# A change to a kernel

A Trainium2 kernel in Tile. Each change is traced through the code before it is run; then its result is given, and at the end why.

## The inputs

From the reference program:

~~~python
kernel_name = 'mk_seq_preln_d2_jaxref_r4_2d83eb'
~~~

The reference program's inputs, by name, type and shape:

~~~text
L0_attn_x: float32 [2, 1024, 512]
L0_attn_Wq: float32 [16, 512, 32]
L0_attn_bq: float32 [16, 32]
L0_attn_Wk: float32 [16, 512, 32]
L0_attn_bk: float32 [16, 32]
L0_attn_Wv: float32 [16, 512, 32]
L0_attn_bv: float32 [16, 32]
L0_attn_Wo: float32 [512, 512]
L0_attn_bo: float32 [512]
L0_ffn_gate_w: float32 [32, 512]
L0_ffn_w_gate_proj: float32 [32, 192, 512]
L0_ffn_w_up_proj: float32 [32, 192, 512]
L0_ffn_w_down_proj: float32 [32, 512, 192]
L1_attn_w_in: float32 [2048, 512]
L1_attn_w_param: float32 [2064, 512]
L1_attn_w_out: float32 [512, 1024]
L1_ffn_lut: float32 [16]
L1_ffn_gate_idx: int32 [1376, 512]
L1_ffn_up_idx: int32 [1376, 512]
L1_ffn_down_idx: int32 [512, 1376]
~~~

## The kernel

This version passes the check below. Parts that the changes do not touch are left out, as marked.

~~~python
from contextlib import ExitStack
from itertools import chain, islice
import concourse.bass as bass
import concourse.tile as tile
from concourse import mybir
from concourse._compat import with_exitstack
F32 = mybir.dt.float32
I32 = mybir.dt.int32
U32 = mybir.dt.uint32
BF16 = mybir.dt.bfloat16
AF = mybir.ActivationFunctionType
ALU = mybir.AluOpType
AX = mybir.AxisListType
PSUM = bass.MemoryType.PSUM
DRAM = bass.MemoryType.DRAM
P = 128
B, T, D = 2, 1024, 512
NT = B * T
NBLK = NT // P
NCC = D // P
# ... lines 21 to 25 left out
E, I, TOPK = 32, 192, 8
NPAIR = E // 2
NHC = 2 * I // P
TT = 512
# ... lines 30 to 34 left out
ROW = D + 1 + E
SH, SD, CT = 16, 64, 8
NHP = SH // 2
NCH = 8
ST = 128
NST = T // ST
NSEQ = ST // 64
SCH = ST // CT
FI, NLUT = 1376, 16
NFC = (FI + P - 1) // P
FTAIL = FI - (NFC - 1) * P
def _moments(nc, g, x_sb, blk, mv):
    stats = g["small"].tile([P, 6], F32, tag="ln_st", name="ln_st")
    nc.vector.bn_stats(stats, x_sb[:, blk, :])
    nc.vector.bn_aggr(mv, stats)
def _norms(nc, g, x_sb, blocks):
    n = len(blocks)
    mv = g["small"].tile([P, n, 2], F32, tag="ln_mv", name="ln_mv")
    for i, blk in enumerate(blocks):
        _moments(nc, g, x_sb, blk, mv[:, i, :])
    rstd = g["small"].tile([P, n], F32, tag="ln_rs", name="ln_rs")
    nc.scalar.activation(rstd, mv[:, :, 1], AF.Sqrt, bias=g["eps"])
    return mv, rstd
def _normed(nc, x_sb, i, blk, norms, pool, row):
    mv, rstd = norms
    xn = pool.tile([P, row[1]], F32, tag=row[0], name="ln_xn")[:, :D]
    nc.vector.tensor_scalar(
        xn, x_sb[:, blk, :], mv[:, i, 0:1], rstd[:, i : i + 1], ALU.subtract, ALU.mult
    )
    return xn
def _turn(nc, g, xn, blk, xnT, psum, tag):
    pt = psum.tile([P, NCC, P], F32, tag=tag, name="ln_pt")
    for cc in range(NCC):
        nc.tensor.transpose(pt[:, cc, :], xn[:, cc * P : (cc + 1) * P], g["ident"])
    nc.scalar.copy(xnT[:, :, blk * P : (blk + 1) * P], pt)
def _layer_norm(nc, g, x_sb, blocks, xnT, pool, psum, tag):
    norms = _norms(nc, g, x_sb, blocks)
    nc.vector.reciprocal(norms[1], norms[1])
    for i, blk in enumerate(blocks):
        xn = _normed(nc, x_sb, i, blk, norms, pool, ("ln_xn", D))
        _turn(nc, g, xn, blk, xnT, psum, tag)
class _Router:
    def __init__(self, tc, g, x_sb, a, pool, rows, acc, kept, left, ready):
        nc = tc.nc
        self.tc, self.g, self.x_sb, self.kept = tc, g, x_sb, kept
        self.pool, self.rows, self.acc, self.left, self.ready = pool, rows, acc, left, ready
        self.sent = [[[] for _ in range(TOPK)] for _ in range(B)]
# ... lines 82 to 87 left out
        self.before = pool.tile([P, P], F32, tag="before", name="before")
# ... lines 89 to 99 left out
        self.first = pool.tile([P, E], I32, tag="first", name="first")
        nc.gpsimd.iota(self.first, pattern=[[CAP, E]], base=1, channel_multiplier=0)
        self.last = pool.tile([P, E], I32, tag="last", name="last")
        nc.gpsimd.iota(self.last, pattern=[[CAP, E]], base=CAP, channel_multiplier=0)
        self.room = pool.tile([P, E], F32, tag="room", name="room")
    def count(self, more):
        s = self.pool.tile([P, E], F32, tag="earlier", name="earlier", bufs=3)
        if self.earlier is None:
            self.tc.nc.vector.tensor_copy(s, more)
        else:
            self.tc.nc.vector.tensor_tensor(s, self.earlier, more, ALU.add)
# ... lines 111 to 115 left out
    def second(self, bank):
        nc = self.tc.nc
        nc.vector.tensor_scalar(
            self.room, self.total(bank), -1.0, float(CAP), ALU.mult, ALU.add
        )
        nc.vector.tensor_scalar(self.room, self.room, float(BACK), None, ALU.min)
        self.earlier = None
    def route(self, blocks, wk, row_of, bank, apart=False):
# ... lines 124 to 128 left out
        mv = g["small"].tile([P, n, 2], F32, tag="ln_mv", name="ln_mv")
        for i, blk in enumerate(blocks):
            _moments(nc, g, x_sb, blk, mv[:, i, :])
            if apart and i + 1 < n:
                yield
        for to in (self.acc[0], self.kept):
# ... lines 135 to 138 left out
        rstd = g["small"].tile([P, n], F32, tag="ln_rs", name="ln_rs")
        nc.scalar.activation(rstd, mv[:, :, 1], AF.Sqrt, bias=g["eps"])
        yield
        nc.vector.reciprocal(rstd, rstd)
        xr = []
        logits = wk.tile([P, n, E], F32, tag="logits", name="logits")
        for i, blk in enumerate(blocks):
            row = row_of(blk)
            xr.append(row)
            nc.vector.tensor_scalar(
                row[:, :D], x_sb[:, blk, :], mv[:, i, 0:1], rstd[:, i : i + 1],
# ... lines 150 to 153 left out
        xT = []
        for row in xr:
# ... lines 156 to 158 left out
            xT.append(wk.tile([P, NCC, P], F32, tag="rt_xT", name="rt_xT", bufs=n))
            nc.scalar.copy(xT[-1], pt)
            yield
        pl = bank("l", [P, n, E])
        for i in range(n):
            for cc in range(NCC):
                nc.tensor.matmul(
                    pl[:, i, :], lhsT=xT[i][:, cc, :],
# ... lines 167 to 181 left out
        for i in range(n):
            more = self.earlier is not None
            nc.tensor.matmul(
                pp[:, i, :], lhsT=self.before, rhs=chosen[:, i, :], start=True, stop=not more
            )
            if more:
# ... lines 188 to 195 left out
        if behind:
            nc.vector.tensor_tensor(valid, pp, each(self.room), ALU.is_lt)
            nc.vector.tensor_tensor(valid, valid, chosen, ALU.mult)
            nc.vector.tensor_tensor(key, each(self.last), pp, ALU.subtract)
        else:
            nc.vector.scalar_tensor_tensor(valid, pp, float(CAP), chosen, ALU.is_lt, ALU.mult)
            nc.vector.tensor_tensor(key, pp, each(self.first), ALU.add)
# ... lines 203 to 221 left out
        nc.vector.reciprocal(den, den)
# ... lines 223 to 235 left out
    def send(self, routed, places, after=None):
        tc = self.tc
        blocks, xr, idx = routed
        for k in places:
            for i, blk in enumerate(blocks):
# ... lines 241 to 256 left out
    def finish(self, bank):
        nc = self.tc.nc
        more = self.pool.tile([P, E], F32, tag="more", name="more")
        nc.vector.tensor_tensor(more, self.total(bank), self.room, ALU.subtract)
        most = self.pool.tile([P, 1], F32, tag="most", name="most")
        nc.vector.tensor_reduce(most, more, AX.X, ALU.max)
# ... lines 263 to 267 left out
def _attention(tc, g, x_sb, a, router, gates, load_gates, make_experts):
    nc = tc.nc
    rows, acc, ready = router.rows, router.acc, router.ready
    with ExitStack() as ctx:
        wp = ctx.enter_context(tc.tile_pool(name="at_w", bufs=1, side="right"))
        ps_f = ctx.enter_context(tc.tile_pool(name="at_ps_f", bufs=2, space=PSUM))
# ... lines 274 to 276 left out
        wk = inner.enter_context(tc.tile_pool(name="at_wk", bufs=2))
        pp = inner.enter_context(tc.tile_pool(name="at_p", bufs=1))
        rp = inner.enter_context(tc.tile_pool(name="at_row", bufs=4))
        ps_s = inner.enter_context(tc.tile_pool(name="at_ps_s", bufs=4, space=PSUM))
# ... lines 281 to 290 left out
        def load_qk(n):
# ... lines 292 to 295 left out
            for t, c in zip(w[n], (0, 2 * I)):
# ... lines 297 to 309 left out
        for i in range(2):
            nc.scalar.dma_start(out=bvo[:, i, :], in_=a["bvo"][i].partition_broadcast(P))
# ... lines 312 to 316 left out
        def clear():
            for n in range(E * CAPB):
                yield rows[1 + n * P : 1 + (n + 1) * P, :], blank
            for n in range(NBLK + 1):
                yield acc[1][n * P : (n + 1) * P, :], blank[:, :D]
            yield acc[0][NT : NT + P, :], blank[:, :D]
        clearing = clear()
        def clear_some(n, after):
            for dst, src in islice(clearing, n):
                t = nc.sync.dma_start(out=dst, in_=src)
# ... lines 327 to 342 left out
        def normalise(b):
            for grp in range(TBLK // 4):
                blocks = range(b * TBLK + grp * 4, b * TBLK + grp * 4 + 4)
                norms = _norms(nc, g, x_sb, blocks)
                yield
                nc.vector.reciprocal(norms[1], norms[1])
                before = None
                for i, blk in enumerate(blocks):
                    xn = _normed(nc, x_sb, i, blk, norms, rp, ("row", ROW))
                    if before:
                        _turn(nc, g, *before, xnT, ps_f, "f")
                    before = xn, blk % TBLK
# ... lines 355 to 383 left out
        def project_qk(i):
            b, gi = divmod(i, NG)
# ... lines 386 to 388 left out
            for hf in range(2):
                tok = slice(hf * 512, (hf + 1) * 512)
                for s, (dst, wn) in enumerate(((q, "wq"), (k, "wk"))):
# ... lines 392 to 400 left out
                    for j in range(4):
                        r, to = j * DH, (j % 2) * 2 * DH
                        o = dst[to : to + DH, j // 2, tok]
# ... lines 404 to 417 left out
        room = 4
# ... lines 419 to 421 left out
        ):
            k0 = 0
            while k0 <= tb:
                if not room:
                    units.append([])
                    room = 4
                k1 = min(tb + 1, k0 + room)
                units[-1].append((tb, pr, k0, k1))
                room -= k1 - k0
                k0 = k1
        def maxima(i, psum, tag):
            q, k = qa[i % 2], ka[i % 2]
            mx = mxs[i] = g["small"].tile(
# ... lines 435 to 438 left out
            for unit in units:
                sp = [psum.tile([P, 512], F32, tag=tag, name="sp") for _ in range(2)]
                at = []
                c0 = 0
                for tb, pr, k0, k1 in unit:
# ... lines 444 to 455 left out
                for hh in range(2):
                    for (tb, pr, k0, k1), (c0, c1) in zip(unit, at):
# ... lines 458 to 492 left out
        division = iter(())
        def finish(i, qt, y):
# ... lines 495 to 503 left out
            sm = g["small"].tile([P, 16], F32, tag="sm", name="sm", bufs=2)
            nc.sync.dma_start(out=sm, in_=sums.rearrange("j (c f) -> (j c) f", f=16))
            yield
            nc.vector.reciprocal(sm, sm)
            nc.sync.dma_start(out=inv.rearrange("j (c f) -> (j c) f", f=16), in_=sm)
            rb = wk.tile([P, 2, 512], F32, tag="rb", name="rb", bufs=1)
            for j in range(4):
                r = (0, 96)[j % 2]
                nc.sync.dma_start(
                    out=rb[r : r + DH, j // 2, :], in_=inv[j].partition_broadcast(DH)
# ... lines 514 to 521 left out
        def scores(i, qt, kb):
# ... lines 523 to 525 left out
            for j in range(4):
                half = slice((j % 2) * 64, (j % 2) * 64 + 64)
                st = ps_s.tile([P, 512], F32, tag="s", name="st")
                nc.tensor.matmul(
                    st[:, c0:],
# ... lines 531 to 541 left out
                e = nc.scalar.activation(pT[:, c0:], st[:, c0:], AF.Exp)
# ... lines 543 to 579 left out
        def run(steps):
            for _ in steps:
                pass
        def route_first():
# ... lines 584 to 588 left out
            def routing():
                for blk in range(0, TBLK, 2):
                    while blk > 2 * len(sent) + 2:
                        yield
                    routed = yield from router.route([blk, blk + 1], wk, row_of, bank)
                    ready.append(router.send(routed, range(TOPK)))
                    yield
            def sending():
                for _ in range(TBLK // 2):
                    while not ready:
                        yield
                    yield from ready.pop(0)
                    sent.append(True)
            return routing(), sending()
        def route_last(y):
            experts = make_experts()
            psum = ctx.enter_context(tc.tile_pool(name="rt_ps", bufs=1, space=PSUM))
            router.mask = None
            experts.banks = {"g": (psum, "g", 3), "t": (psum, "t", 2), "o": (ps_f, "f", 2)}
            def bank(tag, shape):
                if tag == "t":
                    return psum.tile(shape, F32, tag="t", name="rt_t", bufs=2)
                return psum.tile(shape, F32, tag="p", name="rt_" + tag)
# ... lines 612 to 619 left out
            for i, blocks in enumerate(parts):
# ... lines 621 to 623 left out
            def go(r, n=1):
                for _ in range(n):
                    done = advance(routes[r])
                    if done:
                        routed[r] = done[0]
                        run(router.send(routed[r], range(places[r])))
            work = experts.ahead()
            next(work)
            router.second(bank)
# ... lines 633 to 654 left out
        def first_groups():
# ... lines 656 to 659 left out
            for u, _ in enumerate(maxima(0, ps_s, "s")):
# ... lines 661 to 665 left out
        def group(i, beside, sending):
            b, gi = divmod(i, NG)
# ... lines 668 to 670 left out
            more = maxima(i + 1, ps_f, "f") if follows else iter(())
            y = None
            blocks = [(qt, kb) for qt in range(2) for kb in range(4 * qt + 4)]
            made = []
            def one(n):
                nonlocal y
                qt, kb = blocks[n]
                if kb == 0:
                    y = [ps_y.tile([P, 512], F32, tag="y", name="y") for _ in range(2)]
                values(i, qt, kb, made[n], y)
            for n in range(0, len(blocks), 2):
                if n:
                    next(more, None)
                ps, e = scores(i, *blocks[n])
                made.append(ps)
                next(more, None)
                made.append(scores(i, *blocks[n + 1])[0])
                clear_some(8, e)
                if n not in (0, 2):
                    next(more, None)
                elif n == 0:
                    next(more, None)
# ... lines 693 to 698 left out
                if n in (4, 6):
                    next(more, None)
# ... lines 701 to 704 left out
                for _ in range(3):
                    next(sending, None)
            ahead = project_qk(i + 2) if i + 2 < ngr else iter(())
            if i + 2 == NG:
                run(beside)
            run(more)
            first, second = (fold(i + 1, hf) if follows else iter(()) for hf in range(2))
            next(first, None)
            next(ahead, None)
            run(first)
            next(second, None)
            one(len(blocks) - 1)
            for _ in range(2):
                next(ahead, None)
            run(second)
            run(ahead)
            next(division, None)
        ngr = B * NG
        ordered = {getattr(mybir.EngineType, n) for n in ("PE", "DVE", "Activation")}
        with tc.manual_schedule(engines=ordered):
            first_groups()
            beside, sending = iter(()), iter(())
            for i in range(ngr):
# ... lines 728 to 737 left out
                if i == NG - 1:
                    out = project_out(0, yT[0])
                    for _ in range(4):
# ... lines 741 to 745 left out
            for _ in sending:
# ... lines 747 to 751 left out
        with tc.manual_schedule(engines=ordered):
            return route_last(y)
def _look_up(tc, g, a, pool, lut, ffn_w):
# ... lines 755 to 757 left out
    for src, dst in (("gidx", "wg"), ("uidx", "wu")):
        for cc in range(NCC):
            for hf in range(2):
                cols = slice(hf * half, (hf + 1) * half)
                pieces.append((P, half, a[src][:, cc, cols], ffn_w[dst][:, cc, cols]))
    for fc in range(NFC - 1):
        pieces.append((P, D, a["didx"][:, fc, :], ffn_w["wd"][:, fc, :]))
    pieces.append((FTAIL, D, a["didx_tail"], ffn_w["wd_tail"]))
    def load(n, width, src, dst):
        idx = pool.tile([P, half], I32, tag="idx", name="idx", bufs=2)[:n, :width]
        nc.sync.dma_start(out=idx, in_=src)
        return idx
    def shorten(idx, n, width, src, dst):
# ... lines 771 to 773 left out
    idx = load(*pieces[0])
    yield
    short = shorten(idx, *pieces[0])
    for i, (n, width, src, dst) in enumerate(pieces):
        more = pieces[i + 1 : i + 2]
        acc = pool.tile([P, half], F32, tag="acc", name="acc", bufs=2)[:n, :width]
        for k in range(NLUT):
            if k == 0:
                nc.vector.tensor_scalar(
                    acc, short, float(k), lut[:n, k : k + 1], ALU.is_equal, ALU.mult
                )
            else:
                hit = pool.tile([P, half], BF16, tag="hit", name="hit", bufs=2)[:n, :width]
                nc.vector.tensor_scalar(hit, short, float(k), None, ALU.is_equal)
                nc.vector.scalar_tensor_tensor(
                    acc, hit, lut[:n, k : k + 1], acc, ALU.mult, ALU.add
                )
            if k == 1 and more:
                idx = load(*more[0])
            if k == NLUT - 2 and more:
                ahead = shorten(idx, *more[0])
            if k == NLUT - 1:
                nc.sync.dma_start(out=dst, in_=acc)
            yield
        if more:
            short = ahead
def _expert_gates(tc, a, loaded):
    nc = tc.nc
    HB = P // 2
    def load(e, pool, bufs):
        wgu = pool.tile([P, NCC, 2 * I], F32, tag="wgu", name="wgu", bufs=bufs)
        m, t = ((0, P), (HB, 0))[e % 2]
        for s, n in enumerate(("wg", "wu")):
            src = a[n][e // 2]
            c = e % 2 * I
            nc.sync.dma_start(
                out=wgu[:, :, s * P : (s + 1) * P], in_=src[:, :, c + m : c + m + P]
            )
            nc.sync.dma_start(
                out=wgu[:, :, 2 * P + s * HB : 2 * P + (s + 1) * HB],
                in_=src[:, :, c + t : c + t + HB],
            )
        loaded[e] = wgu
    return load
class _Experts:
    def __init__(self, tc, g, a, router, pools, gates, load_gates, loaded):
        self.tc, self.g, self.a, self.router = tc, g, a, router
        self.wk, self.dw = pools
# ... lines 822 to 828 left out
        self.xg, self.wds, self.turned, self.made = {}, {}, {}, {}
# ... lines 830 to 832 left out
        pool, tag, bufs = self.banks[kind]
# ... lines 834 to 838 left out
    def load_rows(self, p):
# ... lines 840 to 854 left out
        tc.declare_no_dep(
            got.ins, group="sent", keep=[s.ins for s in needed],
            reason="the others bring no row of this part",
# ... lines 858 to 860 left out
    def load_weights(self, n):
# ... lines 862 to 866 left out
        HB = P // 2
# ... lines 868 to 893 left out
    def gates(self, p, m):
        nc = self.tc.nc
        HB = P // 2
# ... lines 897 to 905 left out
        if m == 0:
# ... lines 907 to 909 left out
            self.made[p] = hT, hU, s
            self.first = nc.scalar.activation(s[:, :cols], pg, AF.Silu)
        elif m == 1:
            hT, hU, s = self.made[p]
            nc.vector.tensor_tensor(hT[:, :cols], s[:, :cols], pg, ALU.mult)
        else:
            hU = self.made[p][1]
            s = self.wk.tile([P, most], F32, tag="s", name="s", bufs=3)
            nc.scalar.activation(s[HB:, :cols], pg[:HB], AF.Silu)
# ... lines 919 to 922 left out
    def down(self, p):
# ... lines 924 to 926 left out
        HB, HD = P // 2, D // 2
        n = self.blocks(p)
        hT, hU, _ = self.made[p]
        wd, (_, tok, rw) = self.wds[self.order[p][0]], self.turned[p]
# ... lines 931 to 934 left out
        sums = [(j, o) for j, o, _, _ in pieces]
# ... lines 936 to 940 left out
        for j, o, cols, _ in pieces:
# ... lines 942 to 950 left out
        for j, o in sums:
# ... lines 952 to 955 left out
            nc.gpsimd.indirect_dma_start(
                out=self.router.acc[to][:, :],
# ... lines 958 to 961 left out
    def part(self, p):
# ... lines 963 to 978 left out
    def ahead(self):
# ... lines 980 to 1002 left out
    def rest(self, sends, fetch):
        tc, a = self.tc, self.a
        nc = tc.nc
        with ExitStack() as ctx:
            def pool(name, bufs, space=None):
                kw = {} if space is None else {"space": space}
                return ctx.enter_context(
                    tc.tile_pool(name=name, bufs=bufs, reuse_waits="tile", **kw)
# ... lines 1011 to 1019 left out
            def send(k):
                for routed, places in sends:
                    if places == [k]:
                        for _ in self.router.send(routed, places, self.first):
                            pass
# ... lines 1025 to 1030 left out
            for p in range(2, len(self.order)):
                n, back = self.order[p]
                for i, _ in enumerate(self.part(p)):
                    if i == 0 and not back and n + 1 < TOPK:
                        send(n + 1)
                    if p > 4:
                        for _ in range(1 + back + (i < 1 + (not back))):
                            next(look_up, None)
                if back and n >= TOPK:
                    got = next(fetch, None)
                    if got:
                        _after(tc, got, self.first)
            self.down(len(self.order) - 1)
            for _ in chain(look_up, fetch):
                pass
def _left_over(tc, g, kept, a, left, acc):
    nc = tc.nc
    with ExitStack() as ctx:
        wp = ctx.enter_context(tc.tile_pool(name="ex_w", bufs=1))
        wk = ctx.enter_context(tc.tile_pool(name="ex_wk", bufs=1))
# ... lines 1051 to 1068 left out
        for tt in range(NTT):
            blocks = range(TT // P)
            tok = slice(tt * TT, (tt + 1) * TT)
# ... lines 1072 to 1074 left out
            nc.sync.dma_start(out=sums, in_=acc[tok, :].rearrange("(n p) d -> p n d", p=P))
            xnT = wk.tile([P, NCC, TT], F32, tag="xnT", name="xnT")
            norms = _norms(nc, g, x, blocks)
            nc.vector.reciprocal(norms[1], norms[1])
            for i, blk in enumerate(blocks):
                xn = _normed(nc, x, i, blk, norms, wk, ("ln_xn", D))
                _turn(nc, g, xn, i, xnT, ps_o, "o")
            for pair in range(NPAIR):
                w = {}
                for n, m in (("wg", 2 * I), ("wu", 2 * I), ("wd", D)):
# ... lines 1085 to 1088 left out
                nc.scalar.dma_start(out=rw[:, 0, :], in_=e0.partition_broadcast(P))
                nc.scalar.dma_start(out=rw[: P // 2, 1, :], in_=e0.partition_broadcast(P // 2))
                nc.scalar.dma_start(out=rw[P // 2 :, 1, :], in_=e1.partition_broadcast(P // 2))
                nc.scalar.dma_start(out=rw[:, 2, :], in_=e1.partition_broadcast(P))
                hT = wk.tile([P, NHC, TT], F32, tag="hT", name="hT")
                for c in range(NHC):
                    pg = ps_g.tile([P, TT], F32, tag="g", name="pg")
                    pu = ps_u.tile([P, TT], F32, tag="u", name="pu")
                    for dst, n in ((pg, "wg"), (pu, "wu")):
                        for cc in range(NCC):
                            nc.tensor.matmul(
                                dst,
# ... lines 1101 to 1106 left out
                    nc.scalar.activation(s, pg, AF.Silu)
                    nc.gpsimd.tensor_tensor(s, s, rw[:, c, :], ALU.mult)
                    nc.vector.tensor_tensor(hT[:, c, :], s, pu, ALU.mult)
                for j, blk in enumerate(blocks):
# ... lines 1111 to 1117 left out
            nc.sync.dma_start(out=acc[tok, :].rearrange("(n p) d -> p n d", p=P), in_=sums)
def _state_space(tc, g, a, w, acc, x3, then, big, last):
    nc = tc.nc
    HB = P // 2
    NROW = B * SCH
    with ExitStack() as ctx:
        def pool(name, bufs, space=None):
            kw = {} if space is None else {"space": space}
            return ctx.enter_context(
                tc.tile_pool(name=name, bufs=bufs, reuse_waits="tile", **kw)
            )
        one = pool("ss_one", 1)
        xp = pool("ss_x", 2)
        wk = pool("ss_wk", 2)
        ps_f = pool("ss_ps_f", 2, PSUM)
        ps_t = pool("ss_ps_t", 2, PSUM)
        ps_c = pool("ss_ps_c", 1, PSUM)
        dr = pool("ss_dr", 3, DRAM)
        tri, wdt = w["tri"], w["wdt"]
        mask = one.tile([P, P], F32, tag="mask", name="mask")
# ... lines 1138 to 1144 stand in the diff
            for b in range(B):
# ... lines 1146 to 1157 stand in the diff
            yield
            t = xT[st] = xp.tile([P, NCC, B, ST], F32, tag="xT", name="xT")
            for b in range(B):
                xn = wk.tile([P, D], F32, tag="xn", name="xn")
                nc.vector.tensor_scalar(
                    xn, x[:, b, :], mv[:, b, 0:1], rstd[:, b : b + 1],
                    ALU.subtract, ALU.mult,
                )
                pt = ps_t.tile([P, NCC, P], F32, tag="t", name="xn_ps")
                for cc in range(NCC):
                    nc.tensor.transpose(pt[:, cc, :], xn[:, cc * P : (cc + 1) * P], g["ident"])
                nc.scalar.copy(t[:, :, b, :], pt)
            yield
            pd = ps_t.tile([P, B, SH], F32, tag="t", name="dt_ps")
# ... lines 1172 to 1174 left out
                        pd[:, b, :], lhsT=t[:, cc, b, :], rhs=wdt[:, cc, :],
                        start=cc == 0, stop=cc == NCC - 1,
                    )
            dt = wk.tile([P, B, SH], F32, tag="dt", name="dt", bufs=1)
            nc.vector.tensor_copy(dt, pd)
            dt_rows = dr.tile([B, ST, SH], F32, tag="dt_rows", name="dt_rows")
            nc.sync.dma_start(out=dt_rows.rearrange("b p h -> p b h"), in_=dt)
            d = wk.tile([NROW, P], F32, tag="d", name="d", bufs=1)
# ... lines 1183 to 1188 stand in the diff
            nc.scalar.activation(d, d, AF.Exp)
            nc.scalar.activation(d, d, AF.Ln, bias=1.0)
            nc.vector.tensor_scalar(neg, neg, 0.0, None, ALU.min)
            la = wk.tile([NROW, P], F32, tag="la", name="la", bufs=1)
            def order(ap):
                return ap.rearrange("n (t h) -> n h t", t=CT)
            nc.vector.tensor_tensor(
                la.rearrange("n (h t) -> n h t", t=CT), order(neg), order(d), ALU.subtract
            )
            yield
            pt = ps_t.tile([P, NROW], F32, tag="t", name="la_ps")
# ... lines 1200 to 1202 left out
            pc = ps_t.tile([P, P + NROW], F32, tag="t", name="cs_ps")
            nc.tensor.matmul(pc[:NROW, :P], lhsT=laT, rhs=tri, start=True, stop=True)
            nc.tensor.matmul(pc[:, P:], lhsT=tri, rhs=laT, start=True, stop=True)
            c = csT[st] = wk.tile([P, NROW], F32, tag="csT", name="csT", bufs=3)
            nc.vector.tensor_copy(c, pc[:, P:])
            nc.vector.tensor_copy(la, pc[:NROW, :P])
            rows = cs_rows[st] = dr.tile([B, NSEQ, NCH, P], F32, tag="cs_rows", name="cs_rows")
            nc.sync.dma_start(out=rows.rearrange("b s c p -> (b s c) p"), in_=la)
            yield
        def features(st):
            f = ft[st] = {}
            def group(wn, c0):
                pf = ps_f.tile([P, B, ST], F32, tag="f", name="pf")
                for cc in range(NCC):
                    nc.tensor.matmul(
                        pf, lhsT=w[wn][:, cc, c0 : c0 + P], rhs=xT[st][:, cc],
                        start=cc == 0, stop=cc == NCC - 1,
                    )
                return pf
            for n, wn in (("b", "wb"), ("c", "wc"), ("x", "win")):
                f[n] = big.tile([P, SCH, SH, CT], F32, tag="ft_" + n, name="ft_" + n)
                for hp in range(NHP):
                    pf = group(wn, hp * P)
                    for b in range(B):
                        for h2 in range(2):
                            dst = f[n][b * HB : (b + 1) * HB, :, 2 * hp + h2, :]
# ... lines 1229 to 1235 stand in the diff
                    yield
                f[n] = f[n].rearrange("p c h t -> p c (h t)")
            gate[st] = big.tile([P, B, NHP, ST], F32, tag="gate", name="gate")
            for hp in range(NHP):
                pf = group("win", SH * SD + hp * P)
                if hp % 2:
                    nc.vector.tensor_copy(gate[st][:, :, hp, :], pf)
                else:
                    nc.scalar.copy(gate[st][:, :, hp, :], pf)
# ... lines 1245 to 1258 stand in the diff
                nc.tensor.transpose(pt[:, 1, s, :], f["x"][:, s * NCH + c, :], g["ident"])
            bx = wk.tile([P, 2, NSEQ, B, SD], F32, tag="bx", name="bx")
            nc.scalar.copy(bx.rearrange("p k s b d -> p k s (b d)"), pt)
            dec = wk.tile([P, NSEQ, B, P], F32, tag="dec", name="dec")
            for s, b, r in rows_of(c):
                nc.vector.scalar_tensor_tensor(
                    dec[:, s, b], csb[:, s, b], csT[st][:, r : r + 1], mask,
# ... lines 1266 to 1271 stand in the diff
                for s in range(NSEQ):
                    nc.gpsimd.tensor_tensor(
                        xd[:, s], bx[:, 1, s],
                        dec[:, s, :, P - 1 : P].to_broadcast([P, B, SD]), ALU.mult,
                    )
            if c > 0:
                ec = wk.tile([P, NSEQ, P], F32, tag="ec", name="ec")
                for b in range(B):
                    half = slice(b * HB, (b + 1) * HB)
# ... lines 1281 to 1287 stand in the diff
            ps_cb = [
                ps_c.tile([P, NSEQ, P], F32, tag=f"cb{b}", name=f"cb{b}") for b in range(B)
            ]
            for s in range(NSEQ):
                for b in range(B):
                    half = slice(b * HB, (b + 1) * HB)
                    ch = s * NCH + c
                    nc.tensor.matmul(
                        ps_cb[b][:, s, :], lhsT=f["b"][half, ch, :], rhs=f["c"][half, ch, :],
                        start=True, stop=True,
                    )
            wgt = wk.tile([P, NSEQ, B, P], F32, tag="wgt", name="wgt")
            for b in range(B):
                nc.vector.tensor_tensor(wgt[:, :, b, :], ps_cb[b], dec[:, :, b, :], ALU.mult)
            return wgt
        state = [None]
        def products(k, bx, xd, cd, ec, wgt):
            st, c = divmod(k, NCH)
            last = c == NCH - 1
            if not last:
                ps_st = ps_c.tile([P, NSEQ, SD], F32, tag="st", name="ps_st")
                for s in range(NSEQ):
                    for b in range(B):
                        nc.tensor.matmul(
                            ps_st[b * HB : (b + 1) * HB, s, :],
                            lhsT=bx[:, 0, s, b, :], rhs=xd[:, s, b, :],
                            start=True, stop=True,
                        )
            ps_y = ps_c.tile([P, NSEQ, P], F32, tag="y", name="ps_y")
            first = {}
            for s in range(NSEQ):
                for b in range(B):
                    m = nc.tensor.matmul(
                        ps_y[b * HB : (b + 1) * HB, s, :],
                        lhsT=bx[:, 1, s, b, :], rhs=wgt[:, s, b, :],
                        start=s == 0, stop=c == 0 and s == NSEQ - 1,
                    )
                    if s:
                        _after(tc, m, first[b], mybir.DependencyClass.NoSync)
                    first.setdefault(b, m)
            if c > 0:
                for s in range(NSEQ):
                    for b in range(B):
                        half = slice(b * HB, (b + 1) * HB)
                        m = nc.tensor.matmul(
                            ps_y[half, s, :], lhsT=state[0][half, s, :], rhs=cd[half, s, :],
                            start=False, stop=s == NSEQ - 1,
                        )
            if not last:
                new = wk.tile([P, NSEQ, SD], F32, tag="state", name="state")
                if c == 0:
                    nc.vector.tensor_copy(new, ps_st)
                else:
                    for s in range(NSEQ):
                        nc.vector.scalar_tensor_tensor(
                            new[:, s, :], state[0][:, s, :], ec[:, s, P - 1 : P],
# ... lines 1344 to 1346 left out
            for b in range(B):
# ... lines 1348 to 1350 left out
                for h2 in range(2):
                    gt = gate[st][h2 * HB : (h2 + 1) * HB, b].rearrange(
                        "p h (s c t) -> p s c h t", c=NCH, t=CT
                    )[:, :, c]
                    nc.vector.tensor_tensor(gt, y[:, :, :, h2, :], gt, ALU.mult)
        def project_out(st):
            for b in range(B):
                po = ps_t.tile([P, D], F32, tag="t", name="so")
                for hp in range(NHP):
                    nc.tensor.matmul(
                        po, lhsT=gate[st][:, b, hp, :], rhs=w["wout"][:, hp, :],
                        start=hp == 0, stop=hp == NHP - 1,
                    )
                x = xs[st][:, b, :]
                nc.vector.tensor_tensor(x, x, po, ALU.add)
                r = block(st, b) * P
                nc.sync.dma_start(out=x3[r : r + P, :], in_=x)
                yield
# ... lines 1369 to 1417 stand in the diff
        return [b * TBLK + 2 * tt + i for i in range(2) for b in range(B)]
    def load(self, x, blocks):
        for j, blk in enumerate(blocks):
            self.tc.nc.sync.dma_start(
                out=x[:, j, :], in_=self.x3[blk * P : (blk + 1) * P, :]
            )
    def room(self, tt):
        self.xT[tt] = self.big.tile([P, NCC, TT], F32, tag="gate", name="f_xT")
        self.hT[tt] = [
            self.big.tile([P, 4, TT], F32, tag=f"ft_{n}", name="f_hT") for n in "bcx"
        ]
    def unit(self, tt, fc, pool, tag):
# ... lines 1430 to 1437 stand in the diff
                    start=cc == 0, stop=cc == NCC - 1,
                )
        s = pool.tile([P, TT], F32, tag=tag, name="s")
        nc.scalar.activation(s[:n, :], p[0][:n, :], AF.Silu)
# ... lines 1442 to 1465 stand in the diff
        with ExitStack() as ctx:
            def pool(name, bufs, space=None):
                kw = {} if space is None else {"space": space}
                return ctx.enter_context(
                    tc.tile_pool(name=name, bufs=bufs, reuse_waits="tile", **kw)
                )
            wk = pool("ff_wk", 2)
            self.banks = [(pool("ff_ps_g", 2, PSUM), "g"), (pool("ff_ps_u", 2, PSUM), "u")]
            ps_o = pool("ff_ps_o", 2, PSUM)
            ps_t = pool("ff_ps_t", 2, PSUM)
            wd = self.weights[2]
            def rows_of(tt):
                x = wk.tile([P, TT // P, D], F32, tag="x", name="x")
                self.load(x, self.tokens(tt))
                return x
            def normalise(tt):
                x = rows_of(tt)
                self.room(tt)
                _layer_norm(nc, g, x, range(TT // P), self.xT[tt], wk, ps_t, "t")
                return x
            def down(tt, x):
                for j, blk in enumerate(self.tokens(tt)):
                    po = ps_o.tile([P, D], F32, tag="o", name="po")
                    for fc in range(NFC):
                        n = self.rows(fc)
                        nc.tensor.matmul(
                            po, lhsT=self.hT[tt][fc // 4][:n, fc % 4, j * P : (j + 1) * P],
                            rhs=wd[:n, fc, :], start=fc == 0, stop=fc == NFC - 1,
                        )
                    nc.vector.tensor_tensor(x[:, j, :], x[:, j, :], po, ALU.add)
                    nc.sync.dma_start(
                        out=self.out[blk * P : (blk + 1) * P, :], in_=x[:, j, :]
                    )
            x = rows_of(0)
# ... lines 1500 to 1506 stand in the diff
                if tt + 1 < NTT:
                    x = normalise(tt + 1)
            down(*pending)
@with_exitstack
def kernel_body(ctx: ExitStack, tc: tile.TileContext, a: dict, out: bass.AP):
    nc = tc.nc
    const = ctx.enter_context(tc.tile_pool(name="const", bufs=1))
    small = ctx.enter_context(tc.tile_pool(name="small", bufs=4))
    dram = ctx.enter_context(tc.tile_pool(name="dram", bufs=1, space=DRAM))
# ... lines 1516 to 1520 left out
    nc.scalar.dma_start(out=lut, in_=a["lut"][0].partition_broadcast(P))
    g = {
        "small": small, "eps": eps, "ident": ident, "lut": lut,
    }
    rows = dram.tile([1 + E * CAP + NT * TOPK, ROW], F32, tag="rows", name="rows")
    acc = [dram.tile([NT + P, D], F32, tag=f"acc{i}", name=f"acc{i}") for i in range(2)]
    kept = dram.tile([NT, D], F32, tag="kept", name="kept")
    x3 = dram.tile([NT, D], F32, tag="x3", name="x3")
    ffn_w = {
        "wg": dram.tile([P, NCC, FI], F32, tag="f_wg", name="f_wg"),
        "wu": dram.tile([P, NCC, FI], F32, tag="f_wu", name="f_wu"),
# ... lines 1532 to 1535 left out
    first = ExitStack()
    pool = first.enter_context(tc.tile_pool(name="route", bufs=1))
    with tc.tile_pool(name="tokens", bufs=1, side="right") as tok:
        x_sb = tok.tile([P, NBLK, D], F32, tag="x", name="x_sb")
        router = _Router(tc, g, x_sb, a, pool, rows, acc, kept, left, [])
        gates = first.enter_context(tc.tile_pool(name="se_w", bufs=1))
        loaded = {}
        load_gates = _expert_gates(tc, a, loaded)
        def make_experts():
            pools = [
                first.enter_context(tc.tile_pool(name=n, bufs=1, reuse_waits="tile"))
# ... lines 1547 to 1551 left out
    second = ExitStack()
    wo = second.enter_context(
        tc.tile_pool(name="ss_wo", bufs=1, side="right", reuse_waits="tile")
    )
    third = ExitStack()
    wf = third.enter_context(
        tc.tile_pool(name="ss_wf", bufs=1, side="right", reuse_waits="tile")
# ... lines 1559 to 1570 left out
        yield nc.sync.dma_start(out=w["wout"], in_=a["wout"])
        yield nc.sync.dma_start(out=w["tri"], in_=a["consts"][:, 1, :])
        yield nc.sync.dma_start(out=w["wdt"], in_=a["wdt"])
    with tc.manual_schedule(
        engines={getattr(mybir.EngineType, n) for n in ("PE", "DVE", "Activation")}
# ... lines 1576 to 1578 left out
    first.close()
    with tc.If(some > 0):
        _left_over(tc, g, kept, a, left, acc[0])
    def last_weights():
        third.close()
        lw = second.enter_context(
            tc.tile_pool(name="ff_w", bufs=1, side="right", reuse_waits="tile")
        )
        wg = lw.tile([P, NCC, FI], F32, tag="wg", name="wg")
        wu = lw.tile([P, NCC, FI], F32, tag="wu", name="wu")
        for c in range(0, FI, 688):
            for t, n in ((wg, "wg"), (wu, "wu")):
                nc.sync.dma_start(out=t[:, :, c : c + 688], in_=ffn_w[n][:, :, c : c + 688])
        wd = lw.tile([P, NFC, D], F32, tag="wd", name="wd")
        nc.sync.dma_start(out=wd[:, : NFC - 1, :], in_=ffn_w["wd"])
        nc.sync.dma_start(out=wd[:FTAIL, NFC - 1, :], in_=ffn_w["wd_tail"])
# ... lines 1595 to 1601 stand in the diff
    import numpy as np
    head, tok = np.divmod(np.arange(P), CT)
    time = tok * SH + head
    tri = (time[:, None] <= time[None, :]).astype(np.float32)
    strict = (time[:, None] > time[None, :]).astype(np.float32)
    causal = np.triu(np.full((P, P), F32_MIN, np.float32), k=1)
    return np.ascontiguousarray(
        np.stack([np.eye(P, dtype=np.float32), tri, strict, causal], axis=1)
    )
def layout(inputs):
# ... lines 1612 to 1622 left out
    out = {
# ... lines 1624 to 1634 left out
        "wg": experts(i["L0_ffn_w_gate_proj"]),
        "wu": experts(i["L0_ffn_w_up_proj"]),
# ... lines 1637 to 1650 left out
def kernel(**inputs):
# ... lines 1652 to 1654 left out
    from concourse import mybir as _mybir
    from concourse.bass_utils import run_bass_kernel_spmd as _run
# ... lines 1657 to 1668 left out
~~~

## The check

Each version is built for the chip and then run in the instruction-level simulator with its race detector on. The run must end, and the outputs must be finite and agree with the reference within bounds. A version can fail by a data race, a semaphore race, a deadlock, NaN or inf, wrong values, a read of memory that it has not written, or a refusal by the build. The simulator fills memory that was never written with NaN and refuses most reads of bytes that still belong to an earlier tile. Tile gives a tile its slot at its first write; tiles of one tag take their slots in the order in which the code first writes them, while other ready work may be reordered; a deadlock over slots is found when the kernel is built.

## Change 1, to the kernel above

~~~diff
--- before.py
+++ after.py
@@ -1138,7 +1138,8 @@
         nc.vector.tensor_scalar(mask, tri, 1.0, 1e30, ALU.subtract, ALU.mult)
         def block(st, b):
             return (b * T + st * ST) // P
-        xs, xT, cs_rows, csT, gate, ft = {}, {}, {}, {}, {}, {}
+        xs, xT, cs_rows, csT, gate, ft, csbs = {}, {}, {}, {}, {}, {}, {}
+        busy = [False]
         def prepare(st):
             x = xs[st] = xp.tile([P, B, D], F32, tag="x", name="x", bufs=3)
             part = wk.tile([P, B, D], F32, tag="part", name="part", bufs=1)
@@ -1146,12 +1147,13 @@
                 r = slice(block(st, b) * P, (block(st, b) + 1) * P)
                 nc.sync.dma_start(out=x[:, b, :], in_=acc[0][r, :])
                 nc.sync.dma_start(out=part[:, b, :], in_=acc[1][r, :])
+            yield
             mv = g["small"].tile([P, B, 2], F32, tag="ln_mv", name="ln_mv")
             for b in range(B):
                 nc.vector.tensor_tensor(x[:, b, :], x[:, b, :], part[:, b, :], ALU.add)
-                stats = g["small"].tile([P, 6], F32, tag="ln_st", name="ln_st")
-                nc.vector.bn_stats(stats, x[:, b, :])
-                nc.vector.bn_aggr(mv[:, b, :], stats)
+                _moments(nc, g, x, b, mv[:, b, :])
+                if b == 0:
+                    yield
             rstd = g["small"].tile([P, B], F32, tag="ln_rs", name="ln_rs")
             nc.scalar.activation(rstd, mv[:, :, 1], AF.Sqrt, bias=g["eps"])
             nc.vector.reciprocal(rstd, rstd)
@@ -1183,6 +1185,7 @@
             nc.sync.dma_start(
                 out=d, in_=dt_rows.rearrange("b (n t) h -> (b n) (t h)", t=CT)
             )
+            yield
             neg = wk.tile([NROW, P], F32, tag="neg", name="neg", bufs=1)
             nc.vector.tensor_scalar(neg, d, -1.0, None, ALU.mult)
             nc.vector.tensor_tensor(d, d, neg, ALU.min)
@@ -1229,7 +1232,7 @@
                             src = pf[h2 * HB : (h2 + 1) * HB, b, :].rearrange(
                                 "p (c t) -> p c t", t=CT
                             )
-                            if h2 == 0:
+                            if h2 == 0 and not busy[0]:
                                 nc.scalar.copy(dst, src)
                             else:
                                 nc.vector.tensor_copy(dst, src)
@@ -1245,14 +1248,18 @@
                 yield
         def rows_of(c):
             return [(s, b, b * SCH + s * NCH + c) for s in range(NSEQ) for b in range(B)]
+        def load(k):
+            if k < NST * NCH:
+                st, c = divmod(k, NCH)
+                csb = csbs[k] = wk.tile([P, NSEQ, B, P], F32, tag="csb", name="csb", bufs=3)
+                for s in range(NSEQ):
+                    nc.sync.dma_start(
+                        out=csb[:, s], in_=cs_rows[st][:, s, c, :].partition_broadcast(P)
+                    )
         def begin(k):
             st, c = divmod(k, NCH)
             f = ft[st]
-            csb = wk.tile([P, NSEQ, B, P], F32, tag="csb", name="csb", bufs=3)
-            for s in range(NSEQ):
-                nc.sync.dma_start(
-                    out=csb[:, s], in_=cs_rows[st][:, s, c, :].partition_broadcast(P)
-                )
+            csb = csbs.pop(k)
             pt = ps_t.tile([P, 2, NSEQ, P], F32, tag="t", name="bx_ps")
             for s in range(NSEQ):
                 nc.tensor.transpose(pt[:, 0, s, :], f["b"][:, s * NCH + c, :], g["ident"])
@@ -1266,6 +1273,7 @@
                     ALU.subtract, ALU.min,
                 )
             nc.scalar.activation(dec, dec, AF.Exp)
+            yield
             xd = cd = ec = None
             if c < NCH - 1:
                 xd = wk.tile([P, NSEQ, B, SD], F32, tag="xd", name="xd")
@@ -1281,7 +1289,8 @@
                     nc.scalar.activation(ec[half], csb[half, :, b, :], AF.Exp)
                 cd = wk.tile([P, NSEQ, P], F32, tag="cd", name="cd")
                 nc.gpsimd.tensor_tensor(cd, f["c"][:, c :: NCH, :], ec, ALU.mult)
-            return bx, dec, xd, cd, ec
+            made[k] = bx, dec, xd, cd, ec
+        made = {}
         def weights(k, dec):
             st, c = divmod(k, NCH)
             f = ft[st]
@@ -1369,49 +1378,68 @@
         def step(it, n=1):
             for _ in range(n):
                 next(it, None)
-        for st in range(2):
-            for _ in prepare(st):
-                pass
-        for _ in features(0):
+        first, second, feats = prepare(0), prepare(1), features(0)
+        for of, n in ((first, 1), (second, 1), (first, 3), (feats, 4), (first, 1), (feats, 3),
+                      (second, 1), (feats, 2), (second, 1), (feats, 1), (first, 1), (feats, 4),
+                      (first, 1), (second, 1), (feats, 4), (second, 1), (feats, 5), (second, 1),
+                      (feats, 4), (second, 1), (feats, 6)):
+            step(of, n)
+        load(0)
+        load(1)
+        for _ in begin(0):
             pass
-        begun = begin(0)
-        wgt = weights(0, begun[1])
+        wgt = weights(0, made[0][1])
+        ahead = iter(())
         for st in range(NST):
             lasts = iter(())
             if st == NST - 1:
                 last.weights = then()
                 last.banks = [(ps_f, "f"), (ps_f, "f")]
-                lasts = last.begin(wk, ps_t)
-            nc.scalar.activation(gate[st], gate[st], AF.Silu)
+                lasts = last.begin(wk, xp, ps_t)
             feats = features(st + 1) if st + 1 < NST else iter(())
             out = project_out(st - 1) if st else iter(())
-            ahead = prepare(st + 2) if st + 2 < NST else iter(())
             for c in range(NCH):
                 k = st * NCH + c
                 more = k + 1 < NST * NCH
-                if c < NCH - 1:
-                    nxt = begin(k + 1)
+                nxt = begin(k + 1) if more else iter(())
+                load(k + 2)
+                busy[0] = c == 0
+                if c == 0:
+                    nc.scalar.activation(gate[st], gate[st], AF.Silu)
+                if c == 2:
+                    step(ahead)
+                    ahead = prepare(st + 2) if st + 2 < NST else iter(())
+                if c == 3:
+                    step(ahead)
+                step(feats)
+                if c in (4, 5, 6):
+                    step(ahead)
+                step(nxt)
+                step(lasts, (1, 1, 2, 2, 1, 1, 1, 1)[c])
+                step(feats)
+                step(nxt)
                 if c < 2:
                     step(out)
-                step(lasts, (1, 0, 2, 2, 1, 1, 1, 1)[c])
-                step(feats, 2)
-                if c >= 4:
+                if c in (4, 7):
                     step(ahead)
                 step(feats)
-                if c == NCH - 1 and more:
-                    nxt = begin(k + 1)
-                bx, dec, xd, cd, ec = begun
+                bx, dec, xd, cd, ec = made.pop(k)
                 products(k, bx, xd, cd, ec, wgt)
                 if more:
-                    wgt = weights(k + 1, nxt[1])
-                    begun = nxt
+                    wgt = weights(k + 1, made[k + 1][1])
+                if c > 2:
+                    step(lasts)
                 step(feats)
+                busy[0] = False
         for _ in project_out(NST - 1):
+            step(lasts, 2)
+        while last.begun > last.done:
             step(lasts)
 class _FeedForward:
     def __init__(self, tc, g, x3, out, big):
         self.tc, self.g, self.x3, self.out, self.big = tc, g, x3, out, big
         self.hT, self.xT = {}, {}
+        self.begun = self.done = 0
     def rows(self, fc):
         return FTAIL if fc == NFC - 1 else P
     def tokens(self, tt):
@@ -1430,8 +1458,11 @@
         nc = self.tc.nc
         wg, wu, _ = self.weights
         n = self.rows(fc)
+        self.begun = fc + 1
         p = [q.tile([P, TT], F32, tag=k, name="p" + k) for q, k in self.banks]
-        for dst, w in zip(p, (wg, wu)):
+        for i, (dst, w) in enumerate(zip(p, (wg, wu))):
+            if i:
+                yield
             for cc in range(NCC):
                 nc.tensor.matmul(
                     dst[:n, :], lhsT=w[:, cc, fc * P : fc * P + n], rhs=self.xT[tt][:, cc, :],
@@ -1442,24 +1473,27 @@
         nc.vector.tensor_tensor(
             self.hT[tt][fc // 4][:n, fc % 4, :], s[:n, :], p[1][:n, :], ALU.mult
         )
-    def begin(self, wk, psum):
+    def begin(self, wk, xp, psum):
         nc, g = self.tc.nc, self.g
+        x = [
+            wk.tile([P, B, D], F32, tag="part", name="part", bufs=1),
+            xp.tile([P, B, D], F32, tag="x", name="x", bufs=3),
+        ]
         for i in range(2):
-            x = wk.tile([P, B, D], F32, tag="part", name="part", bufs=1)
-            self.load(x, self.tokens(0)[2 * i : 2 * i + 2])
-            norms = _norms(nc, g, x, range(B))
-            yield
-            if i == 0:
-                self.room(0)
-            nc.vector.reciprocal(norms[1], norms[1])
+            self.load(x[i], self.tokens(0)[2 * i : 2 * i + 2])
+        yield
+        norms = [_norms(nc, g, x[i], range(B)) for i in range(2)]
+        yield
+        self.room(0)
+        for i in range(2):
+            nc.vector.reciprocal(norms[i][1], norms[i][1])
             for b in range(B):
-                xn = _normed(nc, x, b, b, norms, wk, ("xn", D))
+                xn = _normed(nc, x[i], b, b, norms[i], wk, ("xn", D))
                 _turn(nc, g, xn, 2 * i + b, self.xT[0], psum, "t")
             yield
-        self.done = 0
         for fc in range(NFC):
+            yield from self.unit(0, fc, wk, "xn")
             self.done = fc + 1
-            self.unit(0, fc, wk, "xn")
             yield
     def rest(self):
         tc, g, nc = self.tc, self.g, self.tc.nc
@@ -1500,7 +1534,8 @@
             pending = None
             for tt in range(NTT):
                 for fc in range(0 if tt else self.done, NFC):
-                    self.unit(tt, fc, wk, "s")
+                    for _ in self.unit(tt, fc, wk, "s"):
+                        pass
                 if pending is not None:
                     down(*pending)
                 pending = (tt, x)
@@ -1595,7 +1630,10 @@
         return wg, wu, wd
     big = second.enter_context(tc.tile_pool(name="ss_big", bufs=2, reuse_waits="tile"))
     last = _FeedForward(tc, g, x3, out, big)
-    _state_space(tc, g, a, w, acc, x3, last_weights, big, last)
+    with tc.manual_schedule(
+        engines={getattr(mybir.EngineType, n) for n in ("PE", "DVE", "Activation")}
+    ):
+        _state_space(tc, g, a, w, acc, x3, last_weights, big, last)
     last.rest()
     second.close()
 def _constants():
~~~

### Trace

1. The diff in order.
- `_state_space` setup: dicts `csbs` and `made`, flag list `busy`.
- `prepare`: new yields after the loads, after `b == 0` and after the DMA into `d`; `_moments` replaces inline statistics. Tags `x` (3), `part` (1), `ln_st`, `ln_mv`.
- `features`: with `busy[0]` set, the `h2 == 0` copy goes to the Vector engine.
- `load(k)`: the `csb` DMAs move out of `begin`; tag `csb`, 3 slots.
- `begin`: a generator with one yield; its result goes to `made[k]`.
- Driver: interleaved prologue, rearranged steps, Silu of the gate at c=0, a new drain of `lasts`.
- `_FeedForward`: `begun`/`done`; `unit` yields between its two matmul groups; `begin` takes a `part` and an `x` tile.
- `rest` drains `unit`; the call of `_state_space` is wrapped in `manual_schedule` for PE, DVE and Activation.

2. Generator lengths. `prepare` has yields after the loads, in `b == 0`, after the reciprocal, after `xT`, after the `d` DMA, after `la`, and at the end: 7. `features` has 3*8 for b, c, x and 8 for the gate: 32. The prologue gives `first` 1+3+1+1+1 = 7, `second` seven single steps, and `feats` 4+3+2+1+4+4+5+4+6 = 33. All bodies therefore run before `begin(0)`. The first `feats` step follows the fourth `first` step, which writes `xT[0]`. Lines 1172-1174 and 1200-1202 are left out; the count of seven agrees in both the prologue and the main loop.

3. Does the prologue jam a one-slot tag? `second` step 1 asks for `part` (bufs=1) before `first` steps 2 and 3 read theirs. Its first write is `nc.sync.dma_start(out=part[:, b, :], ...)`, on an engine outside the ordered set. That DMA waits for the additions of `first`, which depend only on the loads of `first`, issued earlier. Those additions wait for nothing from `second`. Even a strictly in-order SP queue gives no cycle.
The tags `dt`, `d`, `neg` and `la` (bufs=1) are first touched by `second` at its steps 5 and 6, which come after `first` step 7. No two lives overlap there.

4. Main loop, `ahead`. `prepare(st + 2)` is created at c=2. Its steps are c=3: 1; c=4: 2 and 3; c=5: 4; c=6: 5; c=7: 6; and c=2 of the next `st` gives the seventh, through `step(ahead)` before the reassignment. For st=0, `xT[2]` is written at c=5 and `features(2)` starts at st=1, c=0. `cs_rows[2]` and `csT[2]` exist at st=1, c=2, while `load(16)` runs at st=1, c=6 (k=14). For st=5, `prepare(7)` ends at st=6, c=2, and `load(56)` follows at c=6.
Slots: `x[st+2]` takes the slot of `x[st-1]`, whose last use is `project_out(st-1)` at c=0 and 1, before c=3. `xT` has 2 slots, and `xT[st]` was last read by `features(st)` during st-1. Both are free in code order.

5. Is `features` complete when it is needed? It gets four steps for each c, 32 in all, so it reaches its last yield at the end of c=7. At c=7 `begin(k+1)` reads `f["b"]` and `f["x"]`. The 25th step, at c=6, has already executed the rearrangement of `f["x"]`, and each earlier `f[n]` was rearranged sooner. The gate's eighth group is step 32, before Silu at the next c=0. Gate slots: `gate[st+1]` is first written at c=6, and its predecessor `gate[st-1]` was last read at c=1.

6. `load`, `begin` and `made`. `load(0)` and `load(1)` precede `begin(0)`; at k=0 `load(2)` takes the third slot, and at k=1 `load(3)` reuses the slot of csb 0, whose readers were in `begin(0)`. At k=62 and 63 the guard `k < NST * NCH` skips the load, and `nxt` is empty at 63. `step(nxt)` runs twice: the first makes `bx` and `dec`, the second xd, ec and cd and then `made[k]`. `weights(k + 1, made[k + 1][1])` comes after both. `made.pop(k)` finds k=0 from the prologue.
With two slots each, `bx`, `dec`, `xd`, `cd` and `ec` of k+1 take those of k-1, last read by `products(k-1)` or earlier.

7. PSUM. ps_f 2, ps_t 2 and ps_c with tags cb0, cb1, st and y make 8 banks, unchanged. No `ps_t` tile is held across a yield: every transpose or matmul group is evacuated in its own step. Only `unit` holds both `f` banks across its yield, and only at st=7, where `feats` is empty. `ps_y` keeps its order: s=0 starts, s=1 follows with `_after`, and both are PE instructions now in code order. The Trainium skill's PSUM page says `first_mm` clears a whole bank by quadrant; the two `b` halves are different quadrants, so each half's single start stands.

8. The changed copy, `nc.vector.tensor_copy(dst, src)` for `h2 == 0`: source partitions 0-63, destination `b*64`, PSUM fp32 to SBUF. The Vector engine may read PSUM in any dtype according to the Trainium skill's PSUM page, and a copy has one input, so no pair of SBUF inputs arises.

9. The feed-forward start, st=7. Step c=0 loads both tiles: `part` reuses the slot of `prepare(7)`; the `x` tile is the ninth and takes the slot of `x[5]`, finished in `project_out(5)` during st=6. `tokens(0)` names blocks 0, 8, 1 and 9, which `project_out(0)` and `project_out(1)` wrote. c=1 does the norms. c=2 does two steps: `self.room(0)`, then two turns for each tile into the `f_xT` columns of blocks 0-1 and 2-3. `f_xT` takes the slot of `gate[6]`; would that wait on a later reader? `project_out(6)` steps at c=0 and c=1, so its matmuls precede. The `f_hT` tiles take the ft slots of stage 6, read no later than stage 6.
Units: c=3 gives 3 steps, c=4 to 7 two each: 11; the two passes of `project_out(7)` give 4: 15. Fourteen finish fc 0-6; the fifteenth opens fc=7 (`begun` 8, `done` 7); the `while` closes it with one more step. `rest` resumes at `range(8, NFC)`, with no half-done unit lost when `wk` closes.

10. Weights. `last.weights = then()` closes `third` at st=7, when `features(7)` has been fully stepped. The first `unit` matmul waits for DMAs that need only those past matmuls and the `ffn_w` writes. No buffer grows, since `part`, `x` and `csb` keep their shapes and counts.

11. Fixed order on three engines. A cycle here needs a first write whose slot's old tile is read later in code, with that read held behind the write or behind work that waits for it. Steps 3 to 9 find every ordered first write after its predecessor's last reader; the one inversion is `part`, written by DMA, and there the awaited additions of `first` wait for nothing from `second`. GpSimd produces `xd` and `cd` from earlier inputs and holds nothing back.

12. Weighing: no place yields a failure. The riskiest new access is the second `part` load, ahead of the first one's readers in code. It closes because the write is `nc.sync.dma_start`, outside `ordered` engines, and the awaited additions depend only on earlier loads. What remains is the builder's handling of pools closed inside `manual_schedule`, which the lines show no reason to fail. The forecast is that the version passes.

Verdict before the run: it passes the check (chance of passing: 86 in 100).

### Result

The version passed the check. It also gave the right result on a Trainium2 chip.

## Why change 1 passed

A near version read memory that it had not written, or went out of bounds:

~~~text
RuntimeError: Attempt to read data for sbuf tensor f_hT_23422 (id: 3355) accessed memory that's potentially conflicting with
  - ft_c_21969 (line 1226, id: 3196)
~~~

From that version to this one:

~~~diff
--- before.py
+++ after.py
@@ -1433,4 +1433,6 @@
                 busy[0] = False
         for _ in project_out(NST - 1):
+            step(lasts, 2)
+        while last.begun > last.done:
             step(lasts)
 class _FeedForward:
@@ -1438,4 +1440,5 @@
         self.tc, self.g, self.x3, self.out, self.big = tc, g, x3, out, big
         self.hT, self.xT = {}, {}
+        self.begun = self.done = 0
     def rows(self, fc):
         return FTAIL if fc == NFC - 1 else P
@@ -1456,4 +1459,5 @@
         wg, wu, _ = self.weights
         n = self.rows(fc)
+        self.begun = fc + 1
         p = [q.tile([P, TT], F32, tag=k, name="p" + k) for q, k in self.banks]
         for i, (dst, w) in enumerate(zip(p, (wg, wu))):
@@ -1488,8 +1492,7 @@
                 _turn(nc, g, xn, 2 * i + b, self.xT[0], psum, "t")
             yield
-        self.done = 0
         for fc in range(NFC):
+            yield from self.unit(0, fc, wk, "xn")
             self.done = fc + 1
-            yield from self.unit(0, fc, wk, "xn")
             yield
     def rest(self):
~~~

The place most easily broken is the feed-forward unit that is suspended when `_state_space` ends. `unit` now yields between its two matmul groups, so the write to `self.hT` comes only on a second step.

The loop over c at st=7 gives 11 unit steps. In the near version the drain over `project_out(NST - 1)` added one step per yield, 13 in all: fc 0-5 complete, fc=6 stopped at the inner yield. It had already run `self.done = fc + 1`, so done was 7, and `rest` begins at `range(0 if tt else self.done, NFC)`. Nothing wrote fc=6. With `fc // 4` equal to 1 that part lies in the tile tagged `ft_c`, and the message says the read of `f_hT_23422` conflicts with `ft_c_21969`, which fits.

Here `self.done = fc + 1` follows `yield from self.unit(0, fc, wk, "xn")`, and the drain takes 4 steps, 15 in all: fc 0-6 complete and fc=7 half done. Then begun is 8, done is 7, and `while last.begun > last.done:` finishes it before the pools close. The rule, that most reads of bytes still owned by an earlier tile are refused, comes from the check and the message. The kernel before the change was safe because `unit` did not yield.

The trace in hindsight. The deciding step is 9: its 15 unit steps recount correctly, and "no half-done unit lost when `wk` closes" is the condition that the near version broke. Two statements are too broad, without harm. Step 7 says that `unit` holds both `f` banks across its yield, but by then only `p[0]` has been written, so `p[1]` has no slot yet. Step 6 says that `xd`, `cd` and `ec` of k+1 take the slots of k-1, but `xd` is not made at c=7 nor `cd` and `ec` at c=0, so around a stage boundary the slot comes from an earlier chunk. Step 12 ranked "the second `part` load" as riskiest, whereas the neighbouring run failed at the place that step 9 had closed. Step 2 leaned on left-out lines for the yield count of `prepare`; the counts of seven in the prologue and the main loop support it. The pass settles for the build the doubt in step 12 about "pools closed inside `manual_schedule`", and the separate chip run also gave the right result.

To carry over. When a function that a counter records as done becomes a generator, check that the counter advances after its last write, and count the steps to see which unit is left half done when the driver stops.
